# A change to a kernel

A Trainium2 kernel in raw Bass. Each change is traced through the code before it is run; then its result is given, and at the end why.

## The inputs

From the reference program:

~~~python
kernel_name = 'mk_seq_preln_d2_jaxref_r4_cd4da0'
~~~

The reference program's inputs, by name, type and shape:

~~~text
L0_attn_x: float32 [8, 1024, 256]
L0_attn_w_qkv: float32 [768, 256]
L0_attn_w_o: float32 [256, 256]
L0_attn_ln1_g: float32 [256]
L0_attn_ln1_b: float32 [256]
L0_attn_ln2_g: float32 [256]
L0_attn_ln2_b: float32 [256]
L0_attn_mlp_w1: float32 [1024, 256]
L0_attn_mlp_b1: float32 [1024]
L0_attn_mlp_w2: float32 [256, 1024]
L0_attn_mlp_b2: float32 [256]
L0_ffn_W_r: float32 [256, 256]
L0_ffn_W_k: float32 [256, 256]
L0_ffn_W_v: float32 [256, 256]
L0_ffn_mu_r: float32 [256]
L0_ffn_mu_k: float32 [256]
L1_attn_in_proj_w: float32 [1024, 256]
L1_attn_conv_w: float32 [512, 1, 4]
L1_attn_x_proj_w: float32 [96, 512]
L1_attn_dt_proj_w: float32 [512, 64]
L1_attn_dt_proj_b: float32 [512]
L1_attn_A_log: float32 [512, 16]
L1_attn_D: float32 [512]
L1_attn_out_proj_w: float32 [256, 512]
L1_ffn_Wr: float32 [256, 8]
L1_ffn_br: float32 [8]
L1_ffn_W1: float32 [8, 256, 1024]
L1_ffn_b1: float32 [8, 1024]
L1_ffn_W2: float32 [8, 1024, 256]
L1_ffn_b2: float32 [8, 256]
~~~

## The kernel

This version passes the check below. Parts that the changes do not touch are left out, as marked.

~~~python
from contextlib import ExitStack
import concourse.bass as bass
from concourse import mybir
ALU = mybir.AluOpType
ACT = mybir.ActivationFunctionType
AX = mybir.AxisListType
F32 = mybir.dt.float32
BF16 = mybir.dt.bfloat16
U32 = mybir.dt.uint32
P = 128
CREDIT = 4
class Sem:
    def __init__(self, nc, ctx, name, per=1, step=1):
        self.sem = ctx.enter_context(nc.semaphore(name))
        self.per, self.step = per, step
    def at(self, i, k=1):
        return self.sem, (CREDIT + i * self.per + k) * self.step
ATT0, PROBS, TURNED, QUAD = 14, 3, 4, 4
AFTER = ATT0 + 72
TILES, QUADS = 64, 16
SCAN0, INPUT_AT, DECAY_AT, OUT_AT, SUM_AT, GATE_AT = 10, -6, -2, 6, 11, 14
GATE_LOAD_AT = 20
B_LOAD_AT, U_LOAD_AT, C_LOAD_AT = -17, -11, -5
SCAN_STEPS = SCAN0 + 8 * (QUADS - 1) + GATE_AT + 1
SCAN_PERIOD = 136
COSTS = {
# ... lines 27 to 34 left out
    "fetch": [1],
    "expert": [1] * 12 + [0.95] * 13,
}
THREADS = (
    (("head", "attention"), 0, 0.0, 1.0),
    (("mlp", "rwkv", "middle"), 1, 0.0, 1.0),
    (("scan",), 2, 0.041, 0.041 + SCAN_STEPS / SCAN_PERIOD),
    (("back",), 3, 0.16, 0.35),
    (("route",), 3, 0.407, 0.437),
    (("fetch",), 4, 0.437, 0.447),
    (("expert",), 4, 0.467, 0.979),
)
VECTOR_QUADS = 14 * ((5, 13),) + ((1, 4, 7, 10, 13), tuple(range(1, QUADS, 2)))
def form_of(stage, i):
    if stage == "scan":
        return VECTOR_QUADS[i]
    return ("early",) if stage == "back" and i == len(VECTOR_QUADS) - 1 else ()
FORMS = {"scan": set(VECTOR_QUADS), "back": {(), ("early",)}}
def uses_of(stage, form=()):
    if stage == "attention":
        out = [("t1.0", 0, 1), ("t1.1", 0, 1), ("q0", 2, 3), ("q1", 4, 5), ("k0", 6, 7), ("k1", 8, 9),
               ("v0", 10, 11), ("v1", 12, 13)]
        for n in range(32):
            v, odd = divmod(n, 2)
            at = ATT0 + 4 * v
# ... lines 60 to 85 left out
    def __init__(self, bank, n, f):
        self.bank, self.n, self.f = bank, n, f
# ... lines 88 to 108 left out
    order, uses = [], {}
# ... lines 110 to 133 left out
def build_block_stack(nc, d):
    BATCH, SEQ, D = d["x"].shape
    KD = D // P
    GT = 4
    G = GT * P
    GROUPS = SEQ // G
    HEADS, HD = 16, 16
    WINDOW = 128
    FF = d["mlp_w1T"].shape[1]
    KF = FF // P
    ED = d["out_wT"].shape[0]
    KE = ED // P
    NS = d["A_log"].shape[1]
    RANK = d["dt_wT"].shape[0]
    TAPS = d["conv_w"].shape[1]
    EXPERTS, _, MFF = d["W1"].shape
    KM = MFF // P
    EPS = 1e-5
    MASKED = -1e30
    QSCALE = float(HD) ** -0.5
    PAIRS = HEADS // 2
    NQ = 4
    EL = P // NQ
    assert WINDOW == P and SEQ % G == 0 and HD == 16 and GROUPS == 2 and KE * 16 == TILES and NS == 4 * NQ and EL * NQ == P
    order, uses = schedule(BATCH)
    with ExitStack() as ctx:
        def sb(name, shape, dt=F32):
            return ctx.enter_context(nc.sbuf_tensor(name, shape, dt))
        banks = [ctx.enter_context(nc.psum_tensor(f"bank{i}", [P, 512], F32)) for i in range(8)]
        filled = [ctx.enter_context(nc.semaphore(f"filled{i}")) for i in range(8)]
        drained = [ctx.enter_context(nc.semaphore(f"drained{i}")) for i in range(8)]
        def free(u):
            return drained[u.bank], CREDIT + u.n
        def full(u):
            return filled[u.bank], CREDIT + u.f + 1
        def gone(u):
            return drained[u.bank], CREDIT + u.n + 1
# ... lines 171 to 190 left out
        one = sb("one", [1, 1])
        power = sb("power", [P, GT])
        col = {}
        at_col = 0
        for name, n in (("ln1_g", KD), ("ln1_b", KD), ("ln2_g", KD), ("ln2_b", KD), ("mlp_b1", KF),
                        ("mu_r", KD), ("mu_k", KD), ("dt_b", KE), ("D", KE), ("own", 2), ("not_mu_r", KD), ("not_mu_k", KD)):
            col[name] = vecs[:, at_col:at_col + n]
            at_col += n
        assert at_col <= 64
        not_mu = vecs[:, at_col - 2 * KD:at_col]
        y = sb("y", [P, GT, D])
        z = sb("z", [P, GT, D])
        x_in = z
        ao = z[:, :, :].rearrange("p t c -> p (t c)").rearrange("p (r a t) -> p r a t", r=4, a=2)
        nT = sb("nT", [P, KD, G])
        kT = sb("kT", [P, KD, WINDOW + G])
        v_pad = sb("v_pad", [P, 1 + GT, PAIRS, 3, HD])
        neg_max = sb("neg_max", [P, 2, HEADS])
        den = sb("den", [P, 2, HEADS])
        rden = sb("rden", [P, HEADS])
        rden_wide = sb("rden_wide", [P, D])
        q_own = sb("q_own", [P, KD, 2, G])
        aT = q_own[:, :, 0, :]
        prob = sb("prob", [P, PROBS, 2, 2 * P])
        x1 = sb("x1", [P, GROUPS, GT, D])
        zb = sb("zb", [P, GT, D])
# ... lines 217 to 229 left out
        H_RING = 3
# ... lines 231 to 248 left out
        delta_dram = nc.dram_tensor("delta_dram", (2, ED, G), F32, kind="Internal").ap()
        u_dram = nc.dram_tensor("u_dram", (2, ED, G), F32, kind="Internal").ap()
        xc_dram = nc.dram_tensor("xc_dram", (2, ED, G), F32, kind="Internal").ap()
        zs_dram = nc.dram_tensor("zs_dram", (2, ED, G), F32, kind="Internal").ap()
        bc_dram = nc.dram_tensor("bc_dram", (2, 2 * NS, G), F32, kind="Internal").ap()
        x2_dram = nc.dram_tensor("x2_dram", (4, P, GT * D), F32, kind="Internal").ap()
        s_w = ctx.enter_context(nc.semaphore("weights_landed"))
        s_w_later = ctx.enter_context(nc.semaphore("later_weights_landed"))
        s_pool = ctx.enter_context(nc.semaphore("gpsimd_constants"))
        s_diag = ctx.enter_context(nc.semaphore("conv_diag_built"))
        s_a = ctx.enter_context(nc.semaphore("a_log_landed"))
        s_act = ctx.enter_context(nc.semaphore("a_rep_built"))
        s_chain = ctx.enter_context(nc.semaphore("constants_step"))
        s_dve = ctx.enter_context(nc.semaphore("vector_constants"))
        sems = []
        def sem(name, per=1, step=1):
            s = Sem(nc, ctx, name, per, step)
            sems.append(s)
            return s
# ... lines 268 to 286 left out
            def __init__(self, name, per):
                self.stats = sb(f"stats_{name}", [P, GT, 6])
                self.mean_var = sb(f"mean_var_{name}", [P, GT, 3])
                self.rstd = sb(f"rstd_{name}", [P, GT])
                self.shift = sb(f"shift_{name}", [P, GT])
                self.stat = sem(f"ln_stat_{name}", 3 * per)
                self.power = sem(f"ln_rstd_{name}", 2 * per)
                self.out = sem(f"ln_out_{name}", per)
        ln_a, ln_b, ln_c = Norm("a", 3), Norm("b", 2), Norm("c", 1)
        carry_in = sem("carry_in")
        prob_ready = sem("prob_ready", 32)
        values_done = sem("values_done", 8)
        rden_ready = sem("rden_ready", 8)
        rden_wide_ready = sem("rden_wide_ready", 8)
        aT_ready = sem("aT_ready", 8)
        base_sum = sem("base_sum")
        base_ready = sem("base_ready")
        first_column = sem("first_column")
        hidden = sem("hidden", 2)
        mix_half = sem("mix_half", 4)
        mix_ready = sem("mix_ready", 2)
        relu_ready = sem("relu_ready", 2)
        gated_rows = sem("gated_rows", 2)
        tap_first = sem("tap_first", KE)
        taps = sem("taps", 2 * KE)
        edge_sum = sem("edge_sum", 3)
        edge = sem("edge")
# ... lines 314 to 336 left out
        def flat(ap):
            return ap.rearrange("p t c -> p (t c)")
        def tiles(t, n):
            return flat(t[:, 2 * n:2 * n + 2, :])
        def states_kept(i, b, half):
            return state_ready.sem, CREDIT + (i // 2) * 2 * QUADS + (2 * QUADS if i % 2 else 2 * b + half + 1)
# ... lines 343 to 346 left out
        def by_vector(i, b):
            return b in VECTOR_QUADS[i]
        def out_formed(i, b):
            if by_vector(i, b):
                return hc_by_vector.sem, CREDIT + quads_by["vector"].index((i, b)) + 1
            return hc_ready.sem, CREDIT + 2 * quads_by["gpsimd"].index((i, b)) + 2
        def fetched_again(i):
            return i % 2 and i - 1 < 2 * BATCH - 4
        def loads_picked(i):
            pair, kept = i // 2, max(0, i // 2 - (BATCH - 2))
            return (CREDIT + 3 * pair - kept + (3 if fetched_again(i) else 2)) * 16
        def w1_there(i):
            return w1_picked.sem, loads_picked(i)
        def w2_there(i):
            return w2_picked.sem, loads_picked(i)
        def h_of(i, k):
            return h_rows[:, (i * TILES + k) % (4 * H_RING), :]
        def half_of(i, b, half):
            at = 4 * ((i * QUADS + b) % H_RING) + 2 * half
            return h_rows[:, at:at + 2, :]
        def twice(rows):
            return rows.rearrange("p (o t) -> p o t", o=1).broadcast_to([P, 2, G])
        def tile_at(step, offset):
            k, odd = divmod(step - SCAN0 - offset, 2)
            return k if not odd and 0 <= k < TILES else None
        def quad_at(step, offset):
            b, odd = divmod(step - SCAN0 - offset, 8)
            return b if not odd and 0 <= b < QUADS else None
        def turned(g, n):
            slot = n % TURNED
            return nT[:, slot, :] if slot < 2 else flat(x1[:, g, 2 * (slot - 2):2 * (slot - 2) + 2, :])
        def pe_transposes(e, src, u0, u1):
            for c, use in enumerate((u0, u1)):
                e.wait_ge(*free(use))
                for t in range(GT):
                    ins = e.transpose(banks[use.bank][:, t * P:(t + 1) * P], src[:, t, c * P:(c + 1) * P], ident[:, :])
                ins.then_inc(filled[use.bank], 1)
        def pe_product_T(e, use, lhsT, rhs, parts, rows=P, ready=()):
            e.wait_ge(*free(use))
            for n in range(parts):
                if ready:
                    e.wait_ge(*ready[n])
                ins = e.matmul(banks[use.bank][0:rows, :], lhsT(n), rhs(n), start=(n == 0), stop=(n == parts - 1))
            ins.then_inc(filled[use.bank], 1)
        def pe_product_rows(e, use, n, srcT, weight, parts):
            e.wait_ge(*free(use))
            for j in range(2):
                t = 2 * n + j
                for k in range(parts):
                    ins = e.matmul(banks[use.bank][:, j * D:(j + 1) * D], srcT(k, slice(t * P, (t + 1) * P)), weight(k),
                                   start=(k == 0), stop=(k == parts - 1))
            ins.then_inc(filled[use.bank], 1)
        def pe_head(e, i):
            yield from range(6)
        def pe_attention(e, i):
            g = i % GROUPS
            def use(name):
                return uses["attention", i, name]
# ... lines 405 to 420 left out
            def turn(n):
                at = use(f"p{n}")
                e.wait_ge(*free(at))
                e.wait_ge(*prob_ready.at(i, n + 1))
                for par in range(2):
                    for half in range(2):
                        ins = e.transpose(banks[at.bank][:, (2 * par + half) * P:(2 * par + half + 1) * P],
                                          prob[:, n % PROBS, par, half * P:(half + 1) * P], ident[:, :])
                ins.then_inc(filled[at.bank], 1)
            def values_of(w):
# ... lines 431 to 444 left out
                ins.then_inc(values_done.sem, 1)
                e.wait_ge(*rden_wide_ready.at(i, w + 1))
                e.transpose(banks[at.bank][:, P:2 * P], rden_wide[:, k * P:(k + 1) * P],
                            ident[:, :]).then_inc(filled[at.bank], 1)
# ... lines 449 to 462 left out
                yield
            for beat in range(AFTER - ATT0):
                if beat % 8 == 0 and beat < 64:
                    scores_of(beat // 8)
                v, at = divmod(beat - 5, 4)
                if at < 2 and 0 <= v < 16:
                    turn(2 * v + at)
                if beat % 8 == 5 and beat >= 13:
                    values_of((beat - 13) // 8)
                yield
            if i == 0:
                e.wait_ge(s_w_later, 16 * len(LATER_WEIGHTS))
            e.wait_ge(*aT_ready.at(i, 8))
            for n in range(GT // 2):
                pe_product_rows(e, use(f"o{n}"), n, lambda k, t: aT[:, k, t], lambda k: w_o[:, k, :], KD)
            yield
            yield from range(4)
        def pe_mlp(e, i):
            def use(name):
                return uses["mlp", i, name]
            e.wait_ge(*ln_a.out.at(i, 3))
            pe_transposes(e, zb, use("t2.0"), use("t2.1"))
            yield
            yield
            if i >= 4:
# ... lines 488 to 507 left out
            def use(name):
                return uses["rwkv", i, name]
# ... lines 510 to 532 left out
            def use(name):
                return uses["middle", i, name]
# ... lines 535 to 558 left out
            def use(name):
                return uses["scan", i, name]
            def sums(b):
                m, n = divmod(b, 4)
                at = use(f"y{m}")
                if n == 0:
                    e.wait_ge(*free(at))
                e.wait_ge(*out_formed(i, b))
                for c in range(4):
                    ins = e.matmul(banks[at.bank][32 * c:32 * c + 32, :], sum_n[:, :], h_of(i, 4 * b + c),
                                   start=(n == 0), stop=(n == 3), skip_group_check=True)
                ins.then_inc(summed.sem, 1)
# ... lines 571 to 578 left out
            def use(name):
                return uses["back", i, name]
            def out_product(n, parts):
                bank = banks[use(f"w{n}").bank]
                for j in range(2):
                    t = 2 * n + j
                    for k in parts:
                        ins = e.matmul(bank[:, j * D:(j + 1) * D], yg[:, k, t * P:(t + 1) * P], w_out[:, k, :],
                                       start=(k == 0), stop=(k == KE - 1), skip_group_check=True)
                return ins
# ... lines 589 to 609 left out
        def pe_route(e, b):
            yield
            at = uses["route", b, "pick"]
            e.wait_ge(*mean_ready.at(b))
            e.wait_ge(*free(at))
            for k in range(KD):
                e.matmul(banks[at.bank][0:1, 0:EXPERTS], mean[:, k:k + 1], w_route[:, k, :], start=(k == 0), stop=False)
            e.matmul(banks[at.bank][0:1, 0:EXPERTS], one[:, :], b_route[:, :],
                     start=False, stop=True).then_inc(filled[at.bank], 1)
            yield
            yield
        def pe_expert(e, i):
# ... lines 622 to 647 left out
            yield
        def act_transposed(e, pair, out, func=ACT.Copy, scale=None, bias=None):
            for c, use in enumerate(pair):
                e.wait_ge(*full(use))
                if bias is None:
                    ins = e.activation(out(c), banks[use.bank][:, :], func)
                else:
                    ins = e.activation(out(c), banks[use.bank][:, :], func, bias=bias[:, c:c + 1], scale=scale[:, c:c + 1])
                ins.then_inc(drained[use.bank], 1)
        def act_apply(e, ln, i, k, src, dst):
            e.wait_ge(*ln.power.at(i, 2 * k + 2))
            for t in range(GT):
                ins = e.activation(dst[:, t, :], src[:, t, :], ACT.Identity, scale=ln.rstd[:, t:t + 1],
                                   bias=ln.shift[:, t:t + 1])
            ins.then_inc(ln.out.sem, 1)
        def act_head(e, i):
            yield
            yield
            if i:
                e.wait_ge(*base_sum.at(i - 1))
            act_apply(e, ln_a, i, 0, x_in, y)
            yield
            yield
            yield
            act_apply(e, ln_a, i, 1, y, z)
            yield
        def act_attention(e, i):
            g = i % GROUPS
            def use(name):
                return uses["attention", i, name]
            def copy_turned(n):
                at = use(f"p{n}")
                e.wait_ge(*full(at))
                if n >= TURNED:
                    e.wait_ge(*values_done.at(i, (n - TURNED) // QUAD + 1))
                e.activation(turned(g, n), banks[at.bank][:, :], ACT.Copy).then_inc(drained[at.bank], 1)
            def exponentials(n):
                c, p = divmod(n, PAIRS)
                e.wait_ge(*gone(use(f"s{n}")))
                for par in range(2):
                    h = 2 * p + par
                    tile = prob[:, n % PROBS, par, :]
                    ins = e.activation(tile, tile, ACT.Exp, scale=-1.0, bias=neg_max[:, c % 2, h:h + 1],
                                       accum_out=den[:, c % 2, h:h + 1])
                ins.then_inc(prob_ready.sem, 1)
            def copy_values(w):
                at = use(f"a{w}")
                e.wait_ge(*full(at))
                if w > 3:
                    e.wait_ge(*aT_ready.at(i, w - 3))
                e.activation(ao[:, w % 4, :, :], banks[at.bank][:, 0:2 * P].rearrange("p (a t) -> p a t", a=2),
                             ACT.Copy).then_inc(drained[at.bank], 1)
            yield
            if i == 0:
                e.wait_ge(s_w, 16 * len(WEIGHTS))
            act_transposed(e, (use("t1.0"), use("t1.1")), lambda c: nT[:, c, :], ACT.Identity, col["ln1_g"], col["ln1_b"])
            yield
            yield
            for m, name in enumerate(("q0", "q1")):
                at = use(name)
                e.wait_ge(*full(at))
                for par in range(2):
                    ins = e.activation(q_own[:, m, par, :], banks[at.bank][:, :], ACT.Copy, scale=col["own"][:, par:par + 1])
                ins.then_inc(drained[at.bank], 1)
                yield
                yield
            yield from range(ATT0 - 7)
            if i > 1:
                e.wait_ge(*x2_stored.at(i - 2))
            for beat in range(AFTER - ATT0):
                v, at = divmod(beat, 4)
                if at == 3 and v < 16:
                    exponentials(2 * v)
                if at == 1 and 1 <= v <= 16:
                    exponentials(2 * v - 1)
                if at == 2 and 1 <= v <= 16:
                    copy_turned(2 * v - 2)
                if at == 0 and 2 <= v <= 17:
                    copy_turned(2 * v - 3)
                if beat % 8 == 6 and beat >= 14:
                    copy_values((beat - 14) // 8)
                yield
            yield from range(4)
            act_apply(e, ln_a, i, 2, y, zb)
            yield
        def norm_b(c):
            return nb[:, c, :]
        def act_mlp(e, i):
            def use(name):
                return uses["mlp", i, name]
            yield
            if i:
                e.wait_ge(*u_ready.at(i - 1, 4))
# ... lines 741 to 747 left out
            for m in range(KF):
                at = use(f"h{m}")
                e.wait_ge(*full(at))
                e.activation(hT[:, m, :], banks[at.bank][:, :], ACT.Identity,
                             bias=col["mlp_b1"][:, m:m + 1]).then_inc(drained[at.bank], 1)
                yield
                if m < KF - 1:
# ... lines 755 to 764 left out
        def act_rwkv(e, i):
            def use(name):
                return uses["rwkv", i, name]
# ... lines 768 to 784 left out
            for n in range(GT // 2):
                at = use(f"rr{n}")
                e.wait_ge(*full(at))
                e.activation(tiles(zb, n), banks[at.bank][:, :], ACT.Tanh, scale=0.5).then_inc(drained[at.bank], 1)
                yield
                yield
# ... lines 791 to 794 left out
            def use(name):
                return uses["middle", i, name]
# ... lines 797 to 825 left out
            def copy_delta(m):
                at = use(f"dt{m}")
                e.wait_ge(*u_ready.at(i, m + 1))
                e.wait_ge(*zs_stored[m].at(i))
                e.activation(delta[:, m, :], banks[at.bank][:, :], ACT.Copy).then_inc(drained[at.bank], 1)
# ... lines 831 to 844 left out
        def act_scan(e, i):
            def use(name):
                return uses["scan", i, name]
            def decays(k):
                at, m, c = use(f"d{k}"), k // 16, k % 4
                if k % 16 < 4:
                    e.wait_ge(*d_landed[c].at(i, m + 1))
                e.wait_ge(*free(at))
                e.activation(banks[at.bank][:, :], d_rows[:, c, :], ACT.Exp,
                             scale=a_rep[:, k:k + 1]).then_inc(filled[at.bank], 1)
            for step in range(SCAN_STEPS):
                if step == 0 and i == 0:
                    e.wait_ge(s_a, 16 * TILES)
                    e.activation(a_rep[:, :], a_rep[:, :], ACT.Exp).then_inc(s_act, 1)
                    e.wait_ge(s_act, 1)
                    e.activation(a_rep[:, :], a_rep[:, :], ACT.Copy, scale=-1.0).then_inc(s_act, 1)
                    e.wait_ge(s_act, 2)
                k = tile_at(step, DECAY_AT)
# ... lines 863 to 865 left out
        def act_back(e, i):
# ... lines 867 to 875 left out
            for c in range(KD):
                at = uses["back", i, f"t5.{c}"]
                e.wait_ge(*full(at))
                e.activation(y4T[:, c, g * G:(g + 1) * G], banks[at.bank][:, :], ACT.Copy,
                             accum_out=sums[:, g, c:c + 1]).then_inc(drained[at.bank], 1)
            yield
        def act_route(e, b):
            yield from range(3)
        def act_expert(e, i):
            e.wait_ge(*w1_there(i))
            for half in range(2):
                yield
                for j in range(KM // 2):
# ... lines 889 to 892 left out
                    for m in (2 * j, 2 * j + 1):
                        ins = e.activation(eT[:, m, :], banks[at.bank][:, m % 2 * 256:m % 2 * 256 + 256], ACT.Relu,
                                           bias=e_b1[:, m:m + 1])
                    ins.then_inc(drained[at.bank], 1)
                    yield
                    yield
                yield from range(3)
            yield
        def dve_stats(e, ln, i, k, src):
            for t in range(GT):
                ins = e.bn_stats(ln.stats[:, t, :], src[:, t, :])
            ins.then_inc(ln.stat.sem, 1)
            e.wait_ge(*ln.stat.at(i, 3 * k + 1))
            e.wait_ge(*ln.out.at(i, k))
            for t in range(GT):
                ins = e.bn_aggr(ln.mean_var[:, t, 0:2], ln.stats[:, t, :])
            ins.then_inc(ln.stat.sem, 1)
            e.wait_ge(*ln.stat.at(i, 3 * k + 2))
            e.tensor_reduce(ln.rstd[:, :], ln.mean_var[:, :, 1:3], AX.X, ALU.add)
            e.tensor_reduce(ln.shift[:, :], ln.mean_var[:, :, 0:1], AX.X, ALU.add, negate=True).then_inc(ln.stat.sem, 1)
        def dve_head(e, i):
            e.wait_ge(*x_landed.at(i))
            dve_stats(e, ln_a, i, 0, x_in)
            yield
            yield
            yield
            e.wait_ge(*ln_a.out.at(i, 1))
            dve_stats(e, ln_a, i, 1, y)
            yield
            yield
            yield
        def dve_attention(e, i):
            g = i % GROUPS
            def use(name):
                return uses["attention", i, name]
            def masked(n):
                c, p = divmod(n, PAIRS)
                at = use(f"s{n}")
                e.wait_ge(*full(at))
                if n >= PROBS:
                    e.wait_ge(*full(use(f"p{n - PROBS}")))
                mask = bands[:, 0:3:2, :] if (g == 0 and c == 0) else bands[:, 1:3, :]
                for par in range(2):
                    h = 2 * p + par
                    ins = e.tensor_tensor_reduce(
                        prob[:, n % PROBS, par, :].rearrange("p (a k) -> p a k", a=2),
                        banks[at.bank][:, 256 * par:256 * par + 256].rearrange("p (a k) -> p a k", a=2),
                        mask, scale=-1.0, scalar=3.0e38,
                        op0=ALU.add, op1=ALU.min, accum_out=neg_max[:, c % 2, h:h + 1])
                ins.then_inc(drained[at.bank], 1)
            def reciprocals(w):
                c, k = divmod(w, 2)
                heads = slice(8 * k, 8 * k + 8)
                e.wait_ge(*prob_ready.at(i, 4 * w + 4))
                if w > 1:
                    e.wait_ge(*rden_wide_ready.at(i, w - 1))
                e.reciprocal(rden[:, heads], den[:, c % 2, heads]).then_inc(rden_ready.sem, 1)
            if i == 0:
                e.wait_ge(s_w, 16 * len(WEIGHTS))
                for mu in ("mu_r", "mu_k"):
                    ins = e.tensor_scalar(col["not_" + mu], col[mu], -1.0, 1.0, ALU.mult, ALU.add)
                ins.then_inc(s_diag, 1)
            yield from range(7)
            e.wait_ge(*carry_in.at(i))
            for m in range(KD):
                at = use(f"k{m}")
                e.wait_ge(*full(at))
                e.tensor_copy(kT[:, m, WINDOW:WINDOW + G], banks[at.bank][:, :]).then_inc(drained[at.bank], 1)
                yield
                yield
            for n in range(GT // 2):
                at = use(f"v{n}")
                e.wait_ge(*full(at))
                for par in range(2):
                    ins = e.tensor_copy(
                        v_pad[:, 1 + 2 * n:3 + 2 * n, :, 2 * par, :],
                        banks[at.bank][:, :].rearrange("p (t a b d) -> p t a b d", t=2, b=2, d=HD)[:, :, :, par, :])
                ins.then_inc(drained[at.bank], 1)
                yield
                if n == 0:
                    yield
            for beat in range(AFTER - ATT0):
                v, at = divmod(beat, 4)
                if at in (1, 2) and v < 16:
                    masked(2 * v + at - 1)
                if beat % 8 == 2 and beat >= 10 and beat < 72:
                    reciprocals((beat - 10) // 8)
                yield
            yield
            for n in range(GT // 2):
                at = use(f"o{n}")
                e.wait_ge(*full(at))
                e.tensor_tensor(tiles(y, n), banks[at.bank][:, :], tiles(y, n), ALU.add).then_inc(drained[at.bank], 1)
            yield
            e.wait_ge(*gone(use("o0")))
            e.wait_ge(*gone(use("o1")))
            dve_stats(e, ln_a, i, 2, y)
            yield
            yield
            yield
        def dve_mlp(e, i):
            g = i % GROUPS
            def use(name):
                return uses["mlp", i, name]
            yield from range(20)
            e.wait_ge(*base_ready.at(i))
            for t in range(GT):
                at = use(f"m{t}")
                xs = x1[:, g, t, :]
                e.wait_ge(*full(at))
                e.tensor_tensor(xs, banks[at.bank][:, 0:D], xs, ALU.add).then_inc(drained[at.bank], 1)
                yield
                if t < GT - 1:
# ... lines 1006 to 1012 left out
        def dve_rwkv(e, i):
            g = i % GROUPS
            def use(name):
                return uses["rwkv", i, name]
            yield
            yield
            for k in range(KD):
# ... lines 1020 to 1025 left out
                for a, mu in ((1, "mu_k"), (0, "mu_r")):
                    ins = e.scalar_tensor_tensor(out=mixT[:, a, k, :], in0=banks[at.bank][:, :], scalar=col[mu][:, k:k + 1],
                                                 in1=mixT[:, a, k, :], op0=ALU.mult, op1=ALU.add)
                    if a:
                        ins.then_inc(mix_ready.sem, 1)
                ins.then_inc(drained[at.bank], 1)
                yield
            yield
            yield
            for m in range(KD):
                at = use(f"rk{m}")
                e.wait_ge(*relu_ready.at(i, m + 1))
                e.scalar_tensor_tensor(out=kT2[:, m, :], in0=banks[at.bank][:, :], scalar=0.0, in1=kT2[:, m, :],
                                       op0=ALU.max, op1=ALU.mult).then_inc(drained[at.bank], 1)
                yield
                if m == 0:
                    yield
            yield from range(4)
            for n in range(GT // 2):
# ... lines 1045 to 1048 left out
                e.scalar_tensor_tensor(out=banks[at.bank][:, :], in0=tiles(zb, n), scalar=1.0, in1=banks[at.bank][:, :],
                                       op0=ALU.add, op1=ALU.mult).then_inc(gated_rows.sem, 1)
                e.wait_ge(*gated_rows.at(i, n + 1))
                e.scalar_tensor_tensor(out=xs, in0=banks[at.bank][:, :], scalar=0.5, in1=xs,
                                       op0=ALU.mult, op1=ALU.add).then_inc(drained[at.bank], 1)
                yield
                if n == 0:
# ... lines 1056 to 1065 left out
            def use(name):
                return uses["middle", i, name]
# ... lines 1068 to 1086 left out
            def gate(m):
                at = use(f"z{m}")
                e.wait_ge(*zs_half.at(i, m + 1))
                e.scalar_tensor_tensor(out=delta[:, m, :], in0=delta[:, m, :], scalar=1.0, in1=banks[at.bank][:, :],
                                       op0=ALU.add, op1=ALU.mult).then_inc(drained[at.bank], 1)
            def low_in(m):
                at = use(f"dt{m}")
                e.wait_ge(*full(at))
                if m > 1:
                    e.wait_ge(*delta_formed.at(i, m - 1))
                e.tensor_scalar(norm_b(m % 2), banks[at.bank][:, :], col["dt_b"][:, m:m + 1], 40.0,
                                ALU.add, ALU.min).then_inc(sp_in.sem, 1)
            def low_out(m):
                at = use(f"dt{m}")
                e.wait_ge(*sp_ln.at(i, m + 1))
                e.scalar_tensor_tensor(out=banks[at.bank][:, :], in0=banks[at.bank][:, :], scalar=col["dt_b"][:, m:m + 1],
                                       in1=norm_b(m % 2), op0=ALU.add, op1=ALU.max).then_inc(delta_formed.sem, 1)
                e.wait_ge(*delta_formed.at(i, m + 1))
                e.wait_ge(*xc_stored[m].at(i))
                e.tensor_tensor(xc[:, m, :], banks[at.bank][:, :], xc[:, m, :], ALU.mult).then_inc(u_ready.sem, 1)
# ... lines 1107 to 1125 left out
        def dve_scan(e, i):
            def use(name):
                return uses["scan", i, name]
# ... lines 1129 to 1142 left out
            def keep_states(b, half):
                k = 4 * b + 2 * half
                if not by_vector(i, b):
                    e.wait_ge(*gone(use(f"d{k + 1}")))
                    e.tensor_reduce(state[:, k:k + 2], half_of(i, b, half)[:, :, G - 1:G], AX.X, ALU.add).then_inc(state_ready.sem, 1)
            def times_c(k):
# ... lines 1149 to 1156 left out
                ins = e.tensor_tensor(h_of(i, k), banks[at.bank][:, :], c_rows[:, b % 2, :], ALU.mult)
                ins.then_inc(drained[at.bank], 1)
                if k % 4 == 3:
                    e.wait_ge(*gone(at))
                    e.sem_inc(hc_by_vector.sem, 1)
            def gate(m):
                at = use(f"y{m}")
                e.wait_ge(*summed.at(i, 4 * m + 4))
                e.wait_ge(*gate_landed.at(i, 2 * m + 2))
                e.scalar_tensor_tensor(out=banks[at.bank][:, :], in0=yg[:, m, :], scalar=col["D"][:, m:m + 1],
                                       in1=banks[at.bank][:, :], op0=ALU.mult, op1=ALU.add).then_inc(d_added.sem, 1)
                e.wait_ge(*d_added.at(i, m + 1))
                e.scalar_tensor_tensor(out=yg[:, m, :], in0=banks[at.bank][:, :], scalar=0.5, in1=zg[:, :],
                                       op0=ALU.mult, op1=ALU.mult).then_inc(drained[at.bank], 1)
            for step in range(SCAN_STEPS):
                k = tile_at(step, 0)
# ... lines 1173 to 1183 left out
        def dve_back(e, i):
# ... lines 1185 to 1187 left out
            for n in range(GT // 2):
                at = uses["back", i, f"w{n}"]
                xs = tiles(x3[:, g, :, :], n)
                e.wait_ge(*full(at))
                e.tensor_tensor(xs, banks[at.bank][:, :], xs, ALU.add).then_inc(drained[at.bank], 1)
                yield
                if n == 0:
# ... lines 1195 to 1200 left out
        def dve_route(e, b):
# ... lines 1202 to 1206 left out
            e.wait_ge(*mean_sum.at(b))
            e.tensor_scalar(mean[:, :], mean[:, :], 1.0 / SEQ, None, ALU.mult).then_inc(mean_ready.sem, 1)
            yield
            yield
            e.wait_ge(*full(at))
            e.tensor_copy(scores[:, :], banks[at.bank][0:1, 0:EXPERTS]).then_inc(drained[at.bank], 1)
            e.wait_ge(*gone(at))
            e.max(top[:, :], scores[:, :]).then_inc(max_ready.sem, 1)
# ... lines 1215 to 1220 left out
        def dve_expert(e, i):
            yield from range(9)
            for half in range(2):
                for j in range(2):
# ... lines 1225 to 1227 left out
                    e.wait_ge(*b2_added.at(i))
                    e.tensor_tensor(xs, banks[at.bank][:, 0:D], xs, ALU.add).then_inc(drained[at.bank], 1)
                    yield
                    if j == 0:
                        yield
                yield from range(9 if half < 1 else 1)
        def pool_rstd(e, ln, i, k):
            e.wait_ge(*ln.stat.at(i, 3 * k + 3))
            e.tensor_tensor(ln.rstd[:, :], ln.rstd[:, :], power[:, :], ALU.pow).then_inc(ln.power.sem, 1)
            e.wait_ge(*ln.power.at(i, 2 * k + 1))
            e.tensor_tensor(ln.shift[:, :], ln.shift[:, :], ln.rstd[:, :], ALU.mult).then_inc(ln.power.sem, 1)
        def pool_head(e, i):
            yield
            pool_rstd(e, ln_a, i, 0)
            yield
            yield
            yield
            pool_rstd(e, ln_a, i, 1)
            yield
            yield
        def pool_attention(e, i):
            g = i % GROUPS
            def use(name):
                return uses["attention", i, name]
            def widen(w):
                k = w % 2
                e.wait_ge(*rden_ready.at(i, w + 1))
                if w > 1:
                    e.wait_ge(*full(use(f"a{w - 2}")))
                e.tensor_copy(rden_wide[:, k * P:(k + 1) * P].rearrange("p (h d) -> p h d", d=HD),
                              rden[:, 8 * k:8 * k + 8].rearrange("p (h o) -> p h o", o=1).broadcast_to([P, 8, HD])
                              ).then_inc(rden_wide_ready.sem, 1)
            def divide(w):
                c, k = divmod(w, 2)
                e.wait_ge(*gone(use(f"a{w}")))
                e.tensor_tensor(aT[:, k, c * P:(c + 1) * P], ao[:, w % 4, 0, :], ao[:, w % 4, 1, :],
                                ALU.mult).then_inc(aT_ready.sem, 1)
            yield
            e.wait_ge(*full(use("t1.0")))
            if g == 0:
                e.memset(kT[:, :, 0:WINDOW], 0.0)
                ins = e.memset(v_pad[:, 0, :, :, :], 0.0)
            else:
                e.tensor_copy(kT[:, :, 0:WINDOW], kT[:, :, G:G + WINDOW])
                ins = e.tensor_copy(v_pad[:, 0, :, :, :], v_pad[:, GT, :, :, :])
            ins.then_inc(carry_in.sem, 1)
            yield from range(ATT0 - 1)
            for beat in range(AFTER - ATT0):
                if beat % 8 == 3 and beat >= 11:
                    widen((beat - 11) // 8)
                if beat % 8 == 7 and beat >= 15:
                    divide((beat - 15) // 8)
                yield
            yield from range(3)
            pool_rstd(e, ln_a, i, 2)
            yield
            e.wait_ge(*x1_landed.at(i))
            e.tensor_tensor(x1[:, g, :, :], x1[:, g, :, :], y[:, :, :], ALU.add).then_inc(base_sum.sem, 1)
            yield
        def pool_mlp(e, i):
            g = i % GROUPS
            yield from range(6)
            if i == 0:
                e.wait_ge(s_w, 16 * len(WEIGHTS))
# ... lines 1292 to 1315 left out
        def pool_middle(e, i):
            yield from range(13)
            if i % 2 == 0:
                def tap(n, width):
                    return conv_w[:, :, n:n + 1].broadcast_to([P, KE, width])
# ... lines 1321 to 1325 left out
                e.tensor_tensor(edge_parts[:, 1, :, 0:1], xp_tail[:, :, 2:TAPS - 1], tap(2, 1),
                                ALU.mult).then_inc(edge_sum.sem, 1)
                e.wait_ge(*edge_sum.at(i // 2, 1))
                e.tensor_tensor(edge_rows[:, :, 0:TAPS - 2], edge_rows[:, :, 0:TAPS - 2], edge_parts[:, 0, :, :],
# ... lines 1330 to 1334 left out
        def pool_scan(e, i):
            def times_b(b, half):
                m = b // 4
                if half == 0:
                    e.wait_ge(*b_landed[b % 2].at(i, b // 2 + 1))
                    if i * QUADS + b >= H_RING:
                        at = i * QUADS + b - H_RING
                        e.wait_ge(*summed.at(at // QUADS, at % QUADS + 1))
                if b % 4 == 0:
                    for c in (2 * half, 2 * half + 1):
                        e.wait_ge(*u_landed[c].at(i, m + 1))
                e.tensor_tensor(half_of(i, b, half), u_rows[:, 2 * half:2 * half + 2, :], twice(b_rows[:, b % 2, :]),
                                ALU.mult).then_inc(bx_ready.sem, 1)
            def times_c(b, half):
                rows = half_of(i, b, half)
                if half == 0:
                    e.wait_ge(*c_landed[b % 2].at(i, b // 2 + 1))
                e.wait_ge(*gone(uses["scan", i, f"d{4 * b + 2 * half + 1}"]))
                if i % 2 == 0:
                    e.wait_ge(*states_kept(i, b, half))
                e.tensor_tensor(rows, rows, twice(c_rows[:, b % 2, :]), ALU.mult).then_inc(hc_ready.sem, 1)
            for step in range(SCAN_STEPS):
                for half in range(2):
# ... lines 1358 to 1365 left out
        def pool_back(e, i):
            yield from range(7)
            pool_rstd(e, ln_c, i, 0)
            yield
            yield from range(3)
        def pool_route(e, b):
            yield from range(3)
        def pool_expert(e, i):
            xs = x3[:, i % GROUPS, :, :]
            yield from range(7)
            e.wait_ge(*w2_there(i))
            e.wait_ge(*ln_c.out.at(i, 1))
            e.tensor_tensor(xs, xs, e_b2[:, :].rearrange("p (o c) -> p o c", o=1).broadcast_to([P, GT, D]),
                            ALU.add).then_inc(b2_added.sem, 1)
            yield from range(18)
        def sp_head(e, i):
            yield from range(6)
        def sp_attention(e, i):
            yield from range(AFTER - 2)
            e.wait_ge(*values_done.at(i, 8))
            e.dma_start(x1[:, i % GROUPS, :, :], x_view[i]).then_inc(x1_landed.sem, 16)
            yield
            if i + 1 < 2 * BATCH:
                e.wait_ge(*aT_ready.at(i, 8))
                e.dma_start(x_in[:, :, :], x_view[i + 1]).then_inc(x_landed.sem, 16)
            yield
            yield from range(5)
        def sp_mlp(e, i):
            yield from range(30)
        def sp_rwkv(e, i):
            yield from range(17)
            e.wait_ge(*gone(uses["rwkv", i, "rv0"]))
            e.wait_ge(*gone(uses["rwkv", i, "rv1"]))
            if i:
                e.wait_ge(*x2_stored.at(i - 1))
            if i > 3:
                e.wait_ge(*x2_landed.at(i - 4))
            e.dma_start(x2_dram[i % 4], flat(x1[:, i % GROUPS, :, :])).then_inc(x2_stored.sem, 16)
            yield
            yield
            yield
        def sp_middle(e, i):
            def store_gate(m):
                e.wait_ge(*gone(uses["middle", i, f"z{m}"]))
                e.dma_start(zs_dram[i % 2, m * P:(m + 1) * P, :], delta[:, m, :]).then_inc(zs_stored[m].sem, 16)
            def store_delta(m):
                e.wait_ge(*u_ready.at(i, m + 1))
                e.dma_start(u_dram[i % 2, m * P:(m + 1) * P, :], xc[:, m, :]).then_inc(u_stored[m].sem, 16)
                e.wait_ge(*gone(uses["middle", i, f"dt{m}"]))
                e.dma_start(delta_dram[i % 2, m * P:(m + 1) * P, :], delta[:, m, :]).then_inc(d_stored[m].sem, 16)
# ... lines 1416 to 1433 left out
        def sp_scan(e, i):
            def rows_of(m, c):
                return slice(m * P + EL * c, m * P + EL * c + EL)
            def load_delta(m, c):
                if c == 0:
                    e.wait_ge(*d_stored[m].at(i))
                if m:
                    e.wait_ge(*full(uses["scan", i, f"d{16 * m - 4 + c}"]))
                elif i:
                    e.wait_ge(*full(uses["scan", i - 1, f"d{TILES - 4 + c}"]))
                e.dma_start(d_rows[:, c, :], delta_dram[i % 2, rows_of(m, c), :].rearrange(
                    "(e o) t -> e o t", o=1).broadcast_to([EL, NQ, G])).then_inc(d_landed[c].sem, 16)
            def load_u(m, c):
                if c == 0:
                    e.wait_ge(*u_stored[m].at(i))
                n = 4 * (4 * i + m) - 1
                if n > 0:
                    e.wait_ge(*bx_ready.at(n // QUADS, 2 * (n % QUADS) + c // 2 + 1))
                e.dma_start(u_rows[:, c, :], u_dram[i % 2, rows_of(m, c), :].rearrange(
                    "(e o) t -> e o t", o=1).broadcast_to([EL, NQ, G])).then_inc(u_landed[c].sem, 16)
            def load_b(b):
                if b == 0:
                    e.wait_ge(*bc_stored.at(i))
                n = i * QUADS + b - 2
                if n >= 0:
                    e.wait_ge(*bx_ready.at(n // QUADS, 2 * (n % QUADS) + 2))
                e.dma_start(b_rows[:, b % 2, :], bc_dram[i % 2, b % 4 * NQ:b % 4 * NQ + NQ, :].rearrange(
                    "(o n) t -> o n t", o=1).broadcast_to([EL, NQ, G])).then_inc(b_landed[b % 2].sem, 16)
            def load_c(b):
                n = i * QUADS + b - 2
                if n >= 0:
                    e.wait_ge(*out_formed(n // QUADS, n % QUADS))
                at = NS + b % 4 * NQ
                e.dma_start(c_rows[:, b % 2, :], bc_dram[i % 2, at:at + NQ, :].rearrange(
                    "(o n) t -> o n t", o=1).broadcast_to([EL, NQ, G])).then_inc(c_landed[b % 2].sem, 16)
            def load_gate(m):
                rows = slice(m * P, (m + 1) * P)
                if m:
                    e.wait_ge(*gone(uses["scan", i, f"y{m - 1}"]))
                elif i:
                    e.wait_ge(*full(uses["back", i - 1, "w1"]))
                e.wait_ge(*xc_stored[m].at(i))
                e.wait_ge(*zs_stored[m].at(i))
                e.dma_start(yg[:, m, :], xc_dram[i % 2, rows, :]).then_inc(gate_landed.sem, 16)
                e.dma_start(zg[:, :], zs_dram[i % 2, rows, :]).then_inc(gate_landed.sem, 16)
# ... lines 1479 to 1507 left out
        def sp_back(e, i):
            yield
            if i > 1:
                e.wait_ge(*out_stored.at(i - 2, 2))
            e.wait_ge(*x2_stored.at(i))
            e.dma_start(flat(x3[:, i % GROUPS, :, :]), x2_dram[i % 4]).then_inc(x2_landed.sem, 16)
            yield from range(10)
        def sp_route(e, b):
            yield from range(3)
# ... lines 1517 to 1531 left out
        def no_fetch(e, i):
            yield
        def sp_expert(e, i):
            for half in range(2):
                yield from range(12)
                e.wait_ge(*gone(uses["expert", i, f"e{half}.4"]))
                e.wait_ge(*gone(uses["expert", i, f"e{half}.5"]))
                e.dma_start(out_view[i][:, 2 * half:2 * half + 2, :], x3[:, i % 2, 2 * half:2 * half + 2, :]).then_inc(out_stored.sem, 16)
                if half and i + 4 < 2 * BATCH:
                    for dst, src in MLP_WEIGHTS:
                        e.dma_start(dst, src).then_inc(w_back.sem, 16)
            yield
        MLP_WEIGHTS = (
# ... lines 1545 to 1547 left out
        LATER_WEIGHTS = (
# ... lines 1549 to 1559 left out
        WEIGHTS = (
# ... lines 1561 to 1565 left out
        def run(e, **stages):
            begun = {}
            for stage, i, step in order:
                if (stage, i) not in begun:
                    begun[stage, i] = stages[stage](e, i)
                next(begun[stage, i])
            for (stage, i), rest in begun.items():
                assert next(rest, "end") == "end", (stage, i)
        def constants(e):
            e.wait_ge(s_pool, 1)
            e.wait_ge(s_dve, 3)
# ... lines 1577 to 1632 left out
        def _(e):
            constants(e)
            run(e, head=act_head, attention=act_attention, mlp=act_mlp, rwkv=act_rwkv, middle=act_middle,
                scan=act_scan, back=act_back, route=act_route, fetch=no_fetch, expert=act_expert)
        @block.tensor
        def _(e):
            for s in sems:
                e.sem_inc(s.sem, CREDIT * s.step)
            for n in range(8):
                e.sem_inc(filled[n], CREDIT)
                e.sem_inc(drained[n], CREDIT)
            constants(e)
            run(e, head=pe_head, attention=pe_attention, mlp=pe_mlp, rwkv=pe_rwkv, middle=pe_middle,
                scan=pe_scan, back=pe_back, route=pe_route, fetch=no_fetch, expert=pe_expert)
def kernel(**inputs):
# ... lines 1648 to 1651 left out
    def columns(v):
        return np.ascontiguousarray(v.reshape(-1, P).T)
    def transposed(v):
        return np.ascontiguousarray(v.T)
# ... lines 1656 to 1676 left out
    d = {n: nc.dram_tensor(f"in_{n}", v.shape, mybir.dt.from_np(v.dtype), kind="ExternalInput").ap()
         for n, v in arrays.items()}
    x = arrays["x"]
    d["out"] = nc.dram_tensor("out_y", x.shape, mybir.dt.from_np(x.dtype), kind="ExternalOutput").ap()
# ... lines 1681 to 1684 left out
~~~

## The check

Each version is built for the chip and then run in the instruction-level simulator with its race detector on. The run must end, and the outputs must be finite and agree with the reference within bounds. A version can fail by a data race, a semaphore race, a deadlock, NaN or inf, wrong values, a read of memory that it has not written, or a refusal by the build. The simulator fills memory that was never written with NaN and refuses most reads of bytes that still belong to an earlier tile.

## Change 1, to the kernel above

~~~diff
--- before.py
+++ after.py
@@ -44,7 +44,7 @@
     (("fetch",), 4, 0.437, 0.447),
     (("expert",), 4, 0.467, 0.979),
 )
-VECTOR_QUADS = 14 * ((5, 13),) + ((1, 4, 7, 10, 13), tuple(range(1, QUADS, 2)))
+VECTOR_QUADS = 14 * ((),) + ((1, 4, 7, 10, 13), tuple(range(1, QUADS, 2)))
 def form_of(stage, i):
     if stage == "scan":
         return VECTOR_QUADS[i]
@@ -201,7 +201,6 @@
         y = sb("y", [P, GT, D])
         z = sb("z", [P, GT, D])
         x_in = z
-        ao = z[:, :, :].rearrange("p t c -> p (t c)").rearrange("p (r a t) -> p r a t", r=4, a=2)
         nT = sb("nT", [P, KD, G])
         kT = sb("kT", [P, KD, WINDOW + G])
         v_pad = sb("v_pad", [P, 1 + GT, PAIRS, 3, HD])
@@ -298,7 +297,6 @@
         values_done = sem("values_done", 8)
         rden_ready = sem("rden_ready", 8)
         rden_wide_ready = sem("rden_wide_ready", 8)
-        aT_ready = sem("aT_ready", 8)
         base_sum = sem("base_sum")
         base_ready = sem("base_ready")
         first_column = sem("first_column")
@@ -472,7 +470,8 @@
                 yield
             if i == 0:
                 e.wait_ge(s_w_later, 16 * len(LATER_WEIGHTS))
-            e.wait_ge(*aT_ready.at(i, 8))
+            for w in range(8):
+                e.wait_ge(*gone(use(f"a{w}")))
             for n in range(GT // 2):
                 pe_product_rows(e, use(f"o{n}"), n, lambda k, t: aT[:, k, t], lambda k: w_o[:, k, :], KD)
             yield
@@ -690,13 +689,6 @@
                     ins = e.activation(tile, tile, ACT.Exp, scale=-1.0, bias=neg_max[:, c % 2, h:h + 1],
                                        accum_out=den[:, c % 2, h:h + 1])
                 ins.then_inc(prob_ready.sem, 1)
-            def copy_values(w):
-                at = use(f"a{w}")
-                e.wait_ge(*full(at))
-                if w > 3:
-                    e.wait_ge(*aT_ready.at(i, w - 3))
-                e.activation(ao[:, w % 4, :, :], banks[at.bank][:, 0:2 * P].rearrange("p (a t) -> p a t", a=2),
-                             ACT.Copy).then_inc(drained[at.bank], 1)
             yield
             if i == 0:
                 e.wait_ge(s_w, 16 * len(WEIGHTS))
@@ -724,8 +716,6 @@
                     copy_turned(2 * v - 2)
                 if at == 0 and 2 <= v <= 17:
                     copy_turned(2 * v - 3)
-                if beat % 8 == 6 and beat >= 14:
-                    copy_values((beat - 14) // 8)
                 yield
             yield from range(4)
             act_apply(e, ln_a, i, 2, y, zb)
@@ -940,6 +930,12 @@
                         mask, scale=-1.0, scalar=3.0e38,
                         op0=ALU.add, op1=ALU.min, accum_out=neg_max[:, c % 2, h:h + 1])
                 ins.then_inc(drained[at.bank], 1)
+            def divide(w):
+                c, k = divmod(w, 2)
+                at = use(f"a{w}")
+                e.wait_ge(*full(at))
+                e.tensor_tensor(aT[:, k, c * P:(c + 1) * P], banks[at.bank][:, 0:P], banks[at.bank][:, P:2 * P],
+                                ALU.mult).then_inc(drained[at.bank], 1)
             def reciprocals(w):
                 c, k = divmod(w, 2)
                 heads = slice(8 * k, 8 * k + 8)
@@ -947,6 +943,14 @@
                 if w > 1:
                     e.wait_ge(*rden_wide_ready.at(i, w - 1))
                 e.reciprocal(rden[:, heads], den[:, c % 2, heads]).then_inc(rden_ready.sem, 1)
+            def widen(w):
+                k = w % 2
+                e.wait_ge(*rden_ready.at(i, w + 1))
+                if w > 1:
+                    e.wait_ge(*full(use(f"a{w - 2}")))
+                e.tensor_copy(rden_wide[:, k * P:(k + 1) * P].rearrange("p (h d) -> p h d", d=HD),
+                              rden[:, 8 * k:8 * k + 8].rearrange("p (h o) -> p h o", o=1).broadcast_to([P, 8, HD])
+                              ).then_inc(rden_wide_ready.sem, 1)
             if i == 0:
                 e.wait_ge(s_w, 16 * len(WEIGHTS))
                 for mu in ("mu_r", "mu_k"):
@@ -977,6 +981,10 @@
                     masked(2 * v + at - 1)
                 if beat % 8 == 2 and beat >= 10 and beat < 72:
                     reciprocals((beat - 10) // 8)
+                if beat % 8 == 6 and beat >= 14:
+                    divide((beat - 14) // 8)
+                if beat % 8 == 3 and beat >= 11:
+                    widen((beat - 11) // 8)
                 yield
             yield
             for n in range(GT // 2):
@@ -1249,19 +1257,6 @@
             g = i % GROUPS
             def use(name):
                 return uses["attention", i, name]
-            def widen(w):
-                k = w % 2
-                e.wait_ge(*rden_ready.at(i, w + 1))
-                if w > 1:
-                    e.wait_ge(*full(use(f"a{w - 2}")))
-                e.tensor_copy(rden_wide[:, k * P:(k + 1) * P].rearrange("p (h d) -> p h d", d=HD),
-                              rden[:, 8 * k:8 * k + 8].rearrange("p (h o) -> p h o", o=1).broadcast_to([P, 8, HD])
-                              ).then_inc(rden_wide_ready.sem, 1)
-            def divide(w):
-                c, k = divmod(w, 2)
-                e.wait_ge(*gone(use(f"a{w}")))
-                e.tensor_tensor(aT[:, k, c * P:(c + 1) * P], ao[:, w % 4, 0, :], ao[:, w % 4, 1, :],
-                                ALU.mult).then_inc(aT_ready.sem, 1)
             yield
             e.wait_ge(*full(use("t1.0")))
             if g == 0:
@@ -1273,10 +1268,6 @@
             ins.then_inc(carry_in.sem, 1)
             yield from range(ATT0 - 1)
             for beat in range(AFTER - ATT0):
-                if beat % 8 == 3 and beat >= 11:
-                    widen((beat - 11) // 8)
-                if beat % 8 == 7 and beat >= 15:
-                    divide((beat - 15) // 8)
                 yield
             yield from range(3)
             pool_rstd(e, ln_a, i, 2)
@@ -1386,7 +1377,7 @@
             e.dma_start(x1[:, i % GROUPS, :, :], x_view[i]).then_inc(x1_landed.sem, 16)
             yield
             if i + 1 < 2 * BATCH:
-                e.wait_ge(*aT_ready.at(i, 8))
+                e.wait_ge(*full(uses["attention", i, "t1.1"]))
                 e.dma_start(x_in[:, :, :], x_view[i + 1]).then_inc(x_landed.sem, 16)
             yield
             yield from range(5)
~~~

### Trace

1. The diff, in order.
 - `VECTOR_QUADS`: scans 0 to 13 lose quads 5 and 13 on the vector engine; scans 14 and 15 are unchanged.
 - `ao`, a view of `z`, goes, and so does the semaphore `aT_ready`.
 - `pe_attention` waits on `gone(use(f"a{w}"))` for w = 0..7 in place of `aT_ready.at(i, 8)`.
 - `act_attention` loses `copy_values`, its ao-slot wait and its call.
 - `dve_attention` gains `divide` (banks of a0..a7 to `aT`, increments `drained`) and `widen` (`rden` to `rden_wide`).
 - `pool_attention` loses both functions and their calls.
 - `sp_attention` loads the next `x_in` after `full(t1.1)`.

2. `VECTOR_QUADS`: does the tuple still cover every scan, and do the counts agree? 14 + 2 = 16 entries. `FORMS["scan"]` is built from the same tuple, so `()` is a member. For i = 0, `by_vector(0, 5)` is now False, so `out_formed` takes the `hc_ready` branch, and pool's printed `times_c` increments `hc_ready` once per half. `states_kept` for even i expects 2 * 16 = 32 increments; `keep_states` now reduces for all 16 quads and both halves of scans 0 to 12, which is 32. The first quad waits for CREDIT + 1 and the last for CREDIT + 32. The use lists in `uses_of`, `schedule`, and the scan loop bodies are partly left out, so the bank assignment for form `()` cannot be checked. Nothing printed disagrees.

3. Names: does any printed line still use `aT_ready` or `ao`? The users were the PE wait, `copy_values`, pool's `divide` and the SP wait, and all four are altered or removed. `rden_wide_ready` and `rden_ready` keep eight increments per i. `drained` of each a-bank still gets one increment per use, now from `divide` in place of `copy_values`, at the same beat 14 + 8w.

4. `x_in`: can the next load overwrite `z` too early? `z` is written by `act_apply(e, ln_a, i, 1, y, z)` and read by the transposes into t1.0 and t1.1. `pe_transposes` increments for c = 1 last; the Trainium skill's TensorE page states that matmuls start and complete in program order, so `full(t1.1)` covers the t1.0 reads too. With `ao` gone, no other printed reader of `z` remains within attention. The load is ordered after the last read.

5. `widen` on the vector queue. Trip w = 0: `reciprocals(0)` at beat 10 increments `rden_ready`; `widen(0)` at beat 11 waits for CREDIT + 8i + 1, so the same-engine read after write carries a semaphore. Trip w = 2: `reciprocals(2)` at beat 26 waits `rden_wide_ready.at(i, 1)`, the increment of `widen(0)`, before overwriting half 0 of `rden`; `widen(2)` at beat 27 waits `full(a0)`, so the transpose has read half 0 of `rden_wide`. Trip w = 7: reciprocal at beat 66, widen at 67, inside the 72 beats. These accesses are guarded.

6. Can the vector queue, now holding both waits, block itself? `divide(0)` at beat 14 waits `full(a0)`. The PE issues `values_of(0)` at beat 13; its last transpose needs `rden_wide_ready.at(i, 1)`, given by `widen(0)` at vector beat 11. Its turned tiles 0 to 3 come from ACT at beats 6, 8, 10 and 12. Before it in the PE queue is `turn(4)`, needing `exponentials(4)` from ACT beat 11, which needs `masked(4)` from vector beat 9. All precede beat 14. Middle trip w = 3: widen 35, PE 37, divide 38. Last: widen 67, PE 69, divide 70. No printed line gives a cycle; `values_of` and `scores_of` are partly left out.

7. `aT` is `q_own[:, :, 0, :]`. `divide(w)` writes columns of chunk c = w // 2. Does a score product still read them? The scores for chunk c come from `scores_of(2c)` and `scores_of(2c + 1)`, on the PE before `values_of(w)`; `full(a{w})` follows them on that in-order queue. Before the output products the PE waits for `gone` of a0..a7, each met only after its `divide`, since the increment rides that instruction. Thus `aT` is complete before it is read.

8. PSUM access by `divide`: a collision with the PE? The wait on `full(a{w})` follows the last transpose into that bank, and the next user waits on `free`, the `drained` count. The bank has one accessor at a time.

9. Operand legality of `divide`:
 `e.tensor_tensor(aT[:, k, c * P:(c + 1) * P], banks[at.bank][:, 0:P], banks[at.bank][:, P:2 * P], ALU.mult)`.
 The output is SBUF, 128 x 128 fp32. in0 is PSUM bytes 0 to 511 of the bank and in1 is PSUM bytes 512 to 1023. Both are full tensor streams, neither a `[P, 1]` pointer scalar. The Trainium skill's PSUM page states that a VectorE instruction may take at most one tensor input from PSUM; given two, trn2 reads the second as zeros and reports no error. The printed vector instructions elsewhere respect this: `low_out` pairs a bank with `norm_b`, scan `gate` pairs a bank with `yg`, and the residual adds pair a bank with SBUF. The removed `copy_values` put both halves into SBUF before the multiply.

10. Consequence, w = 0: in0 holds unnormalised values and in1 should hold the transposed reciprocals. Read as zeros, the product is 0 over 128 x 128. For w = 3 (c = 1, k = 1) and w = 7 (c = 3, k = 1) it is the same, so all of `aT` is zero. The output products o0 and o1 are then zero, and `tensor_tensor(tiles(y, n), banks, tiles(y, n), ALU.add)` leaves `y` without attention. The norms that follow remain finite. The loss occurs in all groups and flows into x1, the later blocks and the output. The Trainium skill names no build refusal for this operand pair; a builder check would meet the fault earlier, as H.

11. Weighing: semaphores, ring reuse, the `x_in` load and the beat order close on printed lines. The two-PSUM multiply stays open and touches every attention output. By the stated chip behaviour the forecast is finite wrong values. A refusal by the build is the next likely form, and a pass remains possible if the simulator reads both operands faithfully.

Verdict before the run: it gives wrong values (chance of passing: 36 in 100).

### Result

The version was refused by the build.

~~~text
AssertionError: tensor_tensor: in0 and in1 cannot both be in PSUM; an instruction reads at most one non-scalar input from PSUM (copy one to SBUF first)
  line 1621, in _: run(e, head=dve_head, attention=dve_attention, mlp=dve_mlp, rwkv=dve_rwkv, middle=dve_middle,
  line 1562, in run: next(begun[stage, i])
  line 985, in dve_attention: divide((beat - 14) // 8)
  line 937, in divide: e.tensor_tensor(aT[:, k, c * P:(c + 1) * P], banks[at.bank][:, 0:P], banks[at.bank][:, P:2 * P],
~~~

## Trying a fix

Step 9 found this fault: the message names in0 and in1 of `tensor_tensor` in `divide`, and change 1 gives it `banks[at.bank][:, 0:P]` and `banks[at.bank][:, P:2 * P]`. The builder refuses the pair. One half must reach SBUF first, with a counted wait before the multiply; the output slice of `aT` can hold it.

~~~diff
--- before.py
+++ after.py
@@ -298,4 +298,5 @@
         rden_ready = sem("rden_ready", 8)
         rden_wide_ready = sem("rden_wide_ready", 8)
+        aT_half = sem("aT_half", 8)
         base_sum = sem("base_sum")
         base_ready = sem("base_ready")
@@ -935,6 +936,8 @@
                 at = use(f"a{w}")
                 e.wait_ge(*full(at))
-                e.tensor_tensor(aT[:, k, c * P:(c + 1) * P], banks[at.bank][:, 0:P], banks[at.bank][:, P:2 * P],
-                                ALU.mult).then_inc(drained[at.bank], 1)
+                own = aT[:, k, c * P:(c + 1) * P]
+                e.tensor_copy(own, banks[at.bank][:, P:2 * P]).then_inc(aT_half.sem, 1)
+                e.wait_ge(*aT_half.at(i, w + 1))
+                e.tensor_tensor(own, banks[at.bank][:, 0:P], own, ALU.mult).then_inc(drained[at.bank], 1)
             def reciprocals(w):
                 c, k = divmod(w, 2)
~~~

The multiply then has one PSUM input and one SBUF input, and its eight waits per group match eight increments of `aT_half`. The semaphore takes the place of the removed `aT_ready`, so the total does not grow. The copy writes the slice only after `full(a{w})`, as the multiply did, and `drained` still rises once. The remaining risk is a fault in the scan lines left out, where form `()` is new, or an ordering that the refusal hid. A pass is likely. Chance of passing: 83 in 100.

The patched version passed the check.

The run confirms that the patched version builds and passes the whole check, without being run on a chip. The patch cures the fault: the multiply now reads one bank half and one SBUF slice, ordered by `aT_half`. It gives up no part of the change, but adds a vector copy and a wait per `divide`. The scalar engine could make the copy instead, as the removed `copy_values` did, into a buffer of its own.

## Why change 1 failed

The rule that decides the case is that a vector instruction takes at most one non-scalar tensor input from PSUM. The builder asserts it, and step 9 gives the Trainium skill's statement of it for VectorE. Before the change, `copy_values` moved both halves of the bank into `ao`, a view of `z` in SBUF, so the multiply in `pool_attention` had no PSUM operand.

On a chip. The build refuses this version, so no program exists and nothing reaches a chip.

The trace in hindsight. Step 9 found the illegal pair, but step 10 carried it on as zeros, and step 11 ranked "finite wrong values" above a refusal, leaving even a pass open "if the simulator reads both operands faithfully". What was left unsettled is whether the program would be built. Step 10 itself says a builder check "would meet the fault earlier, as H", and the check text has each version built first, with a refusal by the build listed as a way to fail. A certain breach of an operand rule that the builder checks, as it does this one, should therefore have been forecast as a refusal by the build; the zeros in `aT` were never computed. The pass of the patched version bears out step 11 where it says that the semaphores, the `x_in` load and the beat order close.

Some smaller claims went beyond the print. Step 2 gives CREDIT + 1 and CREDIT + 32 for `states_kept`, which holds for i = 0 only, as the base grows by `2 * QUADS` per pair, and it asserts calls of `keep_states` that are not printed. Step 4 names the transposes that read `z` without a printed call, and step 7 ties `scores_of(2c)` to chunk c without the body of that function. Step 11's "close on printed lines" is therefore too strong, the more so as steps 2 and 6 name lines left out. None of these bears on the result.

To carry over. When a change makes a VectorE instruction with two tensor inputs read PSUM, check that at most one non-scalar tensor input lies there. For `tensor_tensor` the builder refuses a breach, before any value is computed.
